# A change to a kernel

A Trainium2 kernel in Tile for eight cores. Each change is traced through the code before it is run; then its result is given, and at the end why.

## The inputs

From the reference program:

~~~python
kernel_name = 'mk_sandwich_d1_jaxref_r4_72d827'
_drawn_inputs = setup_float32
def setup_float32(seed: int=0):
    np.random.seed(seed)
    _w = jnp.asarray
    def _L0_attn_setup():
        import jax, jax.numpy as jnp
        import numpy as np
        D_MODEL = 256
        NUM_HEADS = 16
        D_H = D_MODEL // NUM_HEADS
        BATCH, SEQ = (4, 512)
        key = jax.random.key(0)
        kx, kq, kk, kv, ko = jax.random.split(key, 5)
        sigma = (2.0 / (D_MODEL + D_MODEL)) ** 0.5
        def trunc(k):
            return jax.random.truncated_normal(k, -3.0, 3.0, (D_MODEL, D_MODEL), dtype=jnp.float32) * sigma
        return {'x': jax.random.normal(kx, (BATCH, SEQ, D_MODEL), dtype=jnp.float32), 'Wq': trunc(kq), 'Wk': trunc(kk), 'Wv': trunc(kv), 'Wo': trunc(ko)}
    _L0_attn_in = _L0_attn_setup()
    def _L0_ffn_setup():
        import jax, jax.numpy as jnp
        import numpy as np
        ALPHA = 1.702
        LIMIT = 7.0
        TOP_K = 2
        key = jax.random.key(0)
        ks = jax.random.split(key, 4)
        B, S, H, E, I = (2, 256, 256, 8, 512)
        return {'hidden_states': jax.random.normal(ks[0], (B, S, H), jnp.float32), 'router_weight': jax.random.normal(ks[1], (E, H), jnp.float32), 'router_bias': jnp.zeros((E,), jnp.float32), 'gate_up_proj': jax.random.normal(ks[2], (E, H, 2 * I), jnp.float32) * 0.02, 'gate_up_bias': jnp.zeros((E, 2 * I), jnp.float32), 'down_proj': jax.random.normal(ks[3], (E, I, H), jnp.float32) * 0.02, 'down_bias': jnp.zeros((E, H), jnp.float32)}
    _L0_ffn_in = _L0_ffn_setup()
    _d = {'L0_attn_x': _L0_attn_in['x'], 'L0_attn_Wq': _L0_attn_in['Wq'], 'L0_attn_Wk': _L0_attn_in['Wk'], 'L0_attn_Wv': _L0_attn_in['Wv'], 'L0_attn_Wo': _L0_attn_in['Wo'], 'L0_ffn_router_weight': _L0_ffn_in['router_weight'], 'L0_ffn_router_bias': _L0_ffn_in['router_bias'], 'L0_ffn_gate_up_proj': _L0_ffn_in['gate_up_proj'], 'L0_ffn_gate_up_bias': _L0_ffn_in['gate_up_bias'], 'L0_ffn_down_proj': _L0_ffn_in['down_proj'], 'L0_ffn_down_bias': _L0_ffn_in['down_bias']}
    _x0 = _d['L0_attn_x']
    _d['L0_attn_x'] = jax.random.normal(jax.random.fold_in(jax.random.key(0), 1), (8, 1024, 256), dtype=_x0.dtype)
    del _x0
    return _d
def setup_float32(seed=0):
    import zlib
    import numpy as np
    out = dict(_drawn_inputs(seed))
    spreads = {'L0_ffn_router_bias': (0.0, 0.486),
     'L0_ffn_gate_up_bias': (0.0, 0.1),
     'L0_ffn_down_bias': (0.0, 0.1)}
    factors = {}
    for name, (base, spread) in spreads.items():
        noise = np.random.default_rng([zlib.crc32(name.encode()), seed]).standard_normal(out[name].shape)
        drawn = base * np.exp(spread * noise) if base else spread * noise
        out[name] = jnp.asarray(drawn.astype(out[name].dtype))
    for name, factor in factors.items():
        out[name] = (out[name] * factor).astype(out[name].dtype)
    return out
def setup_inputs():
    return {k: jnp.asarray(v).astype(jnp.bfloat16) for k, v in setup_float32(0).items()}
~~~

## The kernel

This version passes the check below.

~~~python
import concourse.bass as bass
import concourse.tile as tile
from concourse import mybir
from contextlib import ExitStack
BF = mybir.dt.bfloat16
F32 = mybir.dt.float32
U32 = mybir.dt.uint32
I32 = mybir.dt.int32
ALU = mybir.AluOpType
AF = mybir.ActivationFunctionType
PSUM = bass.MemoryType.PSUM
ET = mybir.EngineType
AXX = mybir.AxisListType.X
EPS = 1e-5
GLU2_MAX = 13.999906
G = 128
def input_shard_spec():
    return {"L0_attn_x": (("core_a", "core_b", "hbm"), None, None)}
def kernel(tc, ins, outs):
    nc = tc.nc
    x_in = ins["L0_attn_x"]
    out = outs[0]
    V_, S_, P_, T_ = nc.vector, nc.scalar, nc.gpsimd, nc.tensor
    with ExitStack() as st:
        cp = st.enter_context(tc.tile_pool(name="const", bufs=1))
        wk = st.enter_context(tc.tile_pool(name="work", bufs=2))
        ps = st.enter_context(tc.tile_pool(name="ps", bufs=1, space=PSUM))
        def psum(tag, bufs, dt=F32, n=512):
            n = n if dt == F32 else 2 * n
            return ps.tile([128, n], dt, name=tag, tag=tag, bufs=bufs)
        sc_tile = lambda dt=F32: psum("sc", 2, dt, 1024)
        at_tile = lambda dt=F32: psum("at", 1, dt)
        gu_tile = lambda dt=F32: psum("gu", 2, dt)
        o_tile = lambda: psum("o", 1)
        x_sb = cp.tile([128, 8, 256], BF, name="x_sb")
        wraw = {}
        xt_tile = lambda: wk.tile([128, 16, 256], BF, name="xt", tag="xt", bufs=1)
        wr = xt_tile()
        for i, nm in enumerate(("Wq", "Wk", "Wv", "Wo")):
            wraw[nm] = wr[:, 2 * i:2 * i + 2, :]
        def wload(eng, nm):
            eng.dma_start(out=wraw[nm], in_=ins["L0_attn_" + nm][:, :].rearrange("(a p) i -> p a i", p=128))
        def xload(eng, t, n):
            eng.dma_start(out=x_sb[:, t:t + n, :], in_=x_in[0, 128 * t:128 * (t + n), :].rearrange("(t p) f -> p t f", p=128))
        xload(nc.sync, 0, 2)
        xload(S_, 2, 2)
        wload(nc.sync, "Wq")
        wload(S_, "Wk")
        wload(nc.sync, "Wv")
        wload(S_, "Wo")
        xload(nc.sync, 4, 4)
        ones = cp.tile([128, 128], BF, name="ones")
        V_.memset(ones[:], 1.0)
        ident = cp.tile([128, 128], BF, name="ident")
        P_.affine_select(out=ident[:], in_=ones[:], pattern=[[1, 128]], compare_op=ALU.is_equal,
                         fill=0.0, base=0, channel_multiplier=-1)
        nhalf = cp.tile([128, 8], F32, name="nhalf")
        V_.memset(nhalf[:], -0.5)
        groups = [(0, 4), (4, 3)]
        xsd, ysd = [], []
        for gi, (t0, T) in enumerate(groups):
            NT = 2 * T + 7
            xsd.append(nc.dram_tensor(f"xs{gi}", [NT * G, 256], BF))
            ysd.append(nc.dram_tensor(f"ys{gi}", [NT * G, 256], BF))
        rw = cp.tile([128, 256], BF, name="rw")
        rb = cp.tile([128, 8], BF, name="rb")
        db = cp.tile([128, 256], BF, name="db")
        row0 = cp.tile([128, 128], BF, name="row0")
        upper = cp.tile([128, 128], BF, name="upper")
        iota8 = cp.tile([128, 8], F32, name="iota8")
        iota16 = cp.tile([128, 16], F32, name="iota16")
        eG = cp.tile([128, 8], F32, name="eG")
        thr = cp.tile([128, 8], F32, name="thr")
        iotap = cp.tile([128, 1], F32, name="iotap")
        is127 = cp.tile([128, 1], F32, name="is127")
        ones8 = cp.tile([128, 8], F32, name="ones8")
        eoh = cp.tile([128, 8], BF, name="eoh")
        zer = cp.tile([128, 256], BF, name="zer")
        Wg = cp.tile([128, 8, 2, 1024], BF, name="Wg")
        Wd = cp.tile([128, 8, 4, 256], BF, name="Wd")
        def late_loads():
            P_.memset(rw[:], 0.0)
            nc.sync.dma_start(out=rw[0:8, :], in_=ins["L0_ffn_router_weight"][:, :])
            P_.memset(rb[:], 0.0)
            nc.sync.dma_start(out=rb[0:1, :], in_=ins["L0_ffn_router_bias"][:].rearrange("(a e) -> a e", a=1))
            P_.memset(db[:], 0.0)
            nc.sync.dma_start(out=db[0:8, :], in_=ins["L0_ffn_down_bias"][:, :])
            V_.tensor_scalar(out=db[0:8, :], in0=db[0:8, :], scalar1=2.0, scalar2=None, op0=ALU.mult)
            P_.memset(zer[:], 0.0)
            gup = ins["L0_ffn_gate_up_proj"]
            for e in range(8):
                nc.sync.dma_start(out=Wg[:, e, :, :], in_=gup[e, :, :].rearrange("(k p) n -> p k n", p=128))
            for e in range(0, 8, 2):
                nc.sync.dma_start(out=Wd[:, e:e + 2, :, :], in_=ins["L0_ffn_down_proj"][e:e + 2, :, :].rearrange("e (k p) n -> p e k n", p=128))
            for gi, (t0, T) in enumerate(groups):
                NT = 2 * T + 7
                nc.sync.dma_start(out=xsd[gi][:, :].rearrange("(n p) f -> p n f", p=128), in_=zer[:].unsqueeze(1).to_broadcast([128, NT, 256]))
        def late_consts():
            P_.affine_select(out=row0[:], in_=ones[:], pattern=[[0, 128]], compare_op=ALU.is_equal,
                             fill=0.0, base=0, channel_multiplier=1)
            P_.affine_select(out=upper[:], in_=ones[:], pattern=[[1, 128]], compare_op=ALU.is_gt,
                             fill=0.0, base=0, channel_multiplier=-1)
            P_.iota(iota8[:], pattern=[[1, 8]], base=0, channel_multiplier=0, allow_small_or_imprecise_dtypes=True)
            P_.iota(iota16[:], pattern=[[1, 16]], base=0, channel_multiplier=0, allow_small_or_imprecise_dtypes=True)
            P_.iota(eG[:], pattern=[[G, 8]], base=0, channel_multiplier=0, allow_small_or_imprecise_dtypes=True)
            P_.iota(thr[:], pattern=[[G, 8]], base=G, channel_multiplier=0, allow_small_or_imprecise_dtypes=True)
            P_.iota(iotap[:], pattern=[[0, 1]], base=0, channel_multiplier=1, allow_small_or_imprecise_dtypes=True)
            P_.memset(ones8[:], 1.0)
            V_.tensor_scalar(out=is127[:], in0=iotap[:], scalar1=127.0, scalar2=None, op0=ALU.is_equal)
            V_.tensor_scalar(out=eoh[:], in0=iota8[:], scalar1=iotap[:], scalar2=None, op0=ALU.is_equal)
        def fold_bias():
            gup = ins["L0_ffn_gate_up_proj"]
            for q in range(2):
                bc = xt_tile()[:].rearrange("p (e a) f -> p e (a f)", e=4)
                nc.sync.dma_start(out=bc, in_=gup[4 * q:4 * q + 4, 255:256, :].rearrange("e o n -> o e n").to_broadcast([128, 4, 1024]))
                for e in range(4):
                    V_.tensor_tensor(out=Wg[:, 4 * q + e, :, :], in0=Wg[:, 4 * q + e, :, :], in1=bc[:, e, :].unsqueeze(1).to_broadcast([128, 2, 1024]), op=ALU.subtract)
                    yield
            nc.sync.dma_start(out=Wg[127:128, :, 1, :], in_=ins["L0_ffn_gate_up_bias"][:, :].rearrange("(o e) n -> o e n", o=1))
            V_.tensor_scalar(out=Wg[96:128, :, 1, 512:1024], in0=Wg[96:128, :, 1, 512:1024], scalar1=is127[96:128, :], scalar2=None, op0=ALU.add)
            yield
        def rstd_of(o, var, T):
            ve = wk.tile([128, T], F32, name="ve", tag=f"ve{T}")
            P_.tensor_scalar(out=ve[:], in0=var, scalar1=EPS, scalar2=None, op0=ALU.add)
            P_.tensor_tensor(out=o, in0=ve[:], in1=nhalf[:, 0:T], op=ALU.pow)
        def stats(src, mv_slice):
            s6 = wk.tile([128, 6], F32, name="s6", tag="s6", bufs=4)
            V_.bn_stats(out=s6[:], in_=src)
            V_.bn_aggr(out=mv_slice, in_=s6[:])
        mv = cp.tile([128, 8, 2], F32, name="mv1")
        rs1 = cp.tile([128, 8], F32, name="rs1")
        xn = cp.tile([128, 8, 256], BF, name="xn")
        xnT = cp.tile([128, 2, 1024], BF, name="xnT")
        WT = {}
        for nm in ("Wq", "Wk"):
            WT[nm] = cp.tile([128, 2, 16, 32], BF, name="T" + nm)
            V_.memset(WT[nm][:], 0.0)
        for nm in ("Wv", "Wo"):
            WT[nm] = cp.tile([128, 2, 256], BF, name="T" + nm)
        QT = [cp.tile([128, 1024], BF, name=f"QT{g}") for g in range(4)]
        KT = [cp.tile([128, 1024], BF, name=f"KT{g}") for g in range(4)]
        V = cp.tile([128, 8, 16, 32], BF, name="V")
        def ln1(t0, n):
            for t in range(t0, t0 + n):
                stats(x_sb[:, t, :], mv[:, t, :])
            rstd_of(rs1[:, t0:t0 + n], mv[:, t0:t0 + n, 1], n)
            for t in range(t0, t0 + n):
                V_.tensor_scalar(out=xn[:, t, :], in0=x_sb[:, t, :], scalar1=mv[:, t, 0:1], scalar2=rs1[:, t:t + 1],
                                 op0=ALU.subtract, op1=ALU.mult)
        def wtrans(nm):
            p = gu_tile(BF)
            for a in range(2):
                for k in range(2):
                    c = (k * 2 + a) * 128
                    T_.transpose(p[:, c:c + 128], wraw[nm][:, a, 128 * k:128 * k + 128], ident[:])
            if nm in ("Wq", "Wk"):
                V_.tensor_copy(out=WT[nm][:, :, :, 0:16], in_=p[:, 0:512].rearrange("p (k h d) -> p k h d", k=2, h=16))
            elif nm == "Wv":
                S_.copy(WT[nm][:], p[:, 0:512].rearrange("p (k o) -> p k o", k=2))
            else:
                mo = wk.tile([128, 2], F32, name="mo", tag="mo", bufs=1)
                pv = p[:, 0:512].rearrange("p (k o) -> p k o", k=2)
                V_.reduce_sum(out=mo[:], in_=pv, axis=AXX)
                V_.tensor_scalar(out=mo[:], in0=mo[:], scalar1=1.0 / 256, scalar2=None, op0=ALU.mult)
                for k in range(2):
                    V_.tensor_scalar(out=WT[nm][:, k, :], in0=pv[:, k, :], scalar1=mo[:, k:k + 1], scalar2=None, op0=ALU.subtract)
        def xtrans(hf):
            p = sc_tile(BF)
            for k in range(2):
                for t in range(4):
                    c = k * 1024 + 128 * t
                    T_.transpose(p[:, c:c + 128], xn[:, 4 * hf + t, 128 * k:128 * k + 128], ident[:])
            V_.tensor_copy(out=xnT[:, :, 512 * hf:512 * hf + 512], in_=p[:].rearrange("p (k q) -> p k q", k=2)[:, :, 0:512])
        def proj(hf, g):
            q = slice(512 * hf, 512 * hf + 512)
            for nm, dst in (("Wq", QT), ("Wk", KT)):
                p = gu_tile()
                for k in range(2):
                    T_.matmul(p[:], lhsT=WT[nm][:, k, 4 * g:4 * g + 4, :].rearrange("p a b -> p (a b)"), rhs=xnT[:, k, q], start=k == 0, stop=k == 1)
                if nm == "Wq" or hf == 1:
                    V_.tensor_copy(out=dst[g][:, q], in_=p[:])
                else:
                    S_.copy(dst[g][:, q], p[:])
        def vproj(t):
            p = at_tile()
            for u in range(2):
                for k in range(2):
                    T_.matmul(p[:, 256 * u:256 * u + 256], lhsT=xnT[:, k, 128 * (t + u):128 * (t + u) + 128], rhs=WT["Wv"][:, k, :],
                              start=k == 0, stop=k == 1)
            V_.tensor_copy(out=V[:, t:t + 2, :, 0:16], in_=p[:].rearrange("p (u h d) -> p u h d", u=2, h=16))
        ln1(0, 2)
        ln1(2, 2)
        wtrans("Wq")
        wtrans("Wk")
        xtrans(0)
        proj(0, 0)
        wtrans("Wv")
        P_.memset(V[:, 0:4, :, :], 0.0)
        P_.memset(V[:, 0:4, :, 16:17], 1.0)
        vproj(0)
        vproj(2)
        late_loads()
        for g in range(1, 4):
            proj(0, g)
        rwT = cp.tile([128, 2, 8], BF, name="rwT")
        x1 = cp.tile([128, 8, 256], F32, name="x1")
        h = cp.tile([128, 8, 256], BF, name="h")
        hT = cp.tile([128, 2, 1024], BF, name="hT")
        oTs = {q0: cp.tile([128, 4, n], BF, name=f"oT{q0}") for q0, n in ((0, 512), (512, 384), (896, 128))}
        def attn(q0, nq):
            w = 512 if nq > 256 else nq
            nkp = 512 // w
            oT = oTs[q0]
            nkb = (q0 + nq) // 128
            lag = []
            def pv(g, op, P, kbs, kb0):
                for kb in kbs:
                    lo = max(0, 128 * kb - q0)
                    for j in range(4):
                        T_.matmul(op[32 * j:32 * j + 32, lo:nq], lhsT=V[:, kb, 4 * g + j, :], rhs=P[:, j, kb - kb0, lo:nq],
                                  start=kb == 0, stop=kb == nkb - 1, tile_position=(0, 32 * j))
                if kbs[-1] == nkb - 1:
                    V_.tensor_copy(out=oT[:, g, :], in_=op[:, 0:nq])
            for g in range(4):
                op = o_tile()
                for kb0 in range(0, nkb, nkp):
                    kbs = list(range(kb0, min(nkb, kb0 + nkp)))
                    Pf = wk.tile([128, 2048], BF, name="P", tag="P", bufs=3)
                    P = Pf[:, 0:nkp * 4 * nq].rearrange("p (a k q) -> p a k q", k=nkp, a=4)
                    lo = max(0, 128 * kb0 - q0)
                    for h0 in (0, 2):
                        s = sc_tile()
                        sv = s[:].rearrange("p (a k q) -> p a k q", k=nkp, a=2)
                        for kb in kbs:
                            for j in (h0, h0 + 1):
                                T_.matmul(sv[:, j - h0, kb - kb0, lo:nq], lhsT=KT[g][32 * j:32 * j + 32, 128 * kb:128 * kb + 128],
                                          rhs=QT[g][32 * j:32 * j + 32, q0 + lo:q0 + nq], start=True, stop=True, tile_position=(32 * j, 0))
                        S_.activation(P[:, h0:h0 + 2, 0:len(kbs), lo:nq], sv[:, :, 0:len(kbs), lo:nq], AF.Exp, scale=0.25)
                        if h0 == 0:
                            yield
                    for kb in kbs:
                        lo = max(0, 128 * kb - q0)
                        if 128 * kb >= q0:
                            P_.affine_select(out=P[:, :, kb - kb0, lo:lo + 128], in_=P[:, :, kb - kb0, lo:lo + 128],
                                             pattern=[[0, 4], [1, 128]], compare_op=ALU.is_ge, fill=0.0, base=0, channel_multiplier=-1)
                    lag.append((g, op, P, kbs, kb0))
                    if len(lag) > 1:
                        pv(*lag.pop(0))
                    yield
            while lag:
                pv(*lag.pop(0))
            yield
        def post(q0, nq):
            T = nq // 128
            oT = oTs[q0]
            for ta in range(0, T, 2):
                n = min(2, T - ta)
                tt = q0 // 128 + ta
                pt = gu_tile if ta else at_tile
                p = pt(BF)
                for u in range(n):
                    for g in range(4):
                        T_.transpose(p[:, 512 * u + 128 * g:512 * u + 128 * g + 128], oT[:, g, 128 * (ta + u):128 * (ta + u) + 128], ident[:])
                pv = p[:, 0:512 * n].rearrange("p (h d) -> p h d", d=32)
                rc = wk.tile([128, 16 * n], F32, name="rc", tag=f"rc{n}")
                V_.reciprocal(out=rc[:], in_=pv[:, :, 16])
                on = wk.tile([128, 16 * n, 16], BF, name="on", tag=f"on{n}")
                V_.tensor_tensor(out=on[:], in0=pv[:, :, 0:16], in1=rc[:].unsqueeze(2).to_broadcast([128, 16 * n, 16]), op=ALU.mult)
                yield
                p2 = pt(BF)
                for u in range(n):
                    for k in range(2):
                        T_.transpose(p2[:, 256 * u + 128 * k:256 * u + 128 * k + 128], on[:, 16 * u + 8 * k:16 * u + 8 * k + 8, :].rearrange("p a b -> p (a b)"), ident[:])
                onT = wk.tile([128, 256 * n], BF, name="onT", tag=f"onT{n}")
                V_.tensor_copy(out=onT[:], in_=p2[:, 0:256 * n])
                yield
                p3 = pt()
                mv2 = wk.tile([128, n, 2], F32, name="mv2", tag=f"mv2_{n}")
                for u in range(n):
                    for k in range(2):
                        T_.matmul(p3[:, 256 * u:256 * u + 256], lhsT=onT[:, 256 * u + 128 * k:256 * u + 128 * k + 128], rhs=WT["Wo"][:, k, :], start=k == 0, stop=k == 1)
                for u in range(n):
                    stats(p3[:, 256 * u:256 * u + 256], mv2[:, u, :])
                r = wk.tile([128, n], F32, name="r1", tag=f"r1{n}")
                rstd_of(r[:], mv2[:, :, 1], n)
                mv3 = wk.tile([128, n, 2], F32, name="mv3", tag=f"mv3_{n}")
                for u in range(n):
                    V_.scalar_tensor_tensor(out=x1[:, tt + u, :], in0=p3[:, 256 * u:256 * u + 256], scalar=r[:, u:u + 1], in1=x_sb[:, tt + u, :],
                                            op0=ALU.mult, op1=ALU.add)
                    stats(x1[:, tt + u, :], mv3[:, u, :])
                r2 = wk.tile([128, n], F32, name="r2", tag=f"r2{n}")
                rstd_of(r2[:], mv3[:, :, 1], n)
                for u in range(n):
                    V_.tensor_scalar(out=h[:, tt + u, :], in0=x1[:, tt + u, :], scalar1=mv3[:, u, 0:1], scalar2=r2[:, u:u + 1], op0=ALU.subtract, op1=ALU.mult)
                p4 = pt(BF)
                for u in range(n):
                    for k in range(2):
                        T_.transpose(p4[:, 256 * k + 128 * u:256 * k + 128 * u + 128], h[:, tt + u, 128 * k:128 * k + 128], ident[:])
                V_.tensor_copy(out=hT[:, :, 128 * tt:128 * tt + 128 * n], in_=p4[:, 0:512].rearrange("p (k q) -> p k q", k=2)[:, :, 0:128 * n])
                V_.memset(h[:, tt:tt + n, 255:256], 1.0)
                yield
        def route(t0, T):
            lg = at_tile()
            for t in range(T):
                o = lg[:, 8 * t:8 * t + 8]
                for k in range(2):
                    T_.matmul(o, lhsT=hT[:, k, 128 * (t0 + t):128 * (t0 + t) + 128], rhs=rwT[:, k, :], start=k == 0, stop=False)
                T_.matmul(o, lhsT=row0[:], rhs=rb[:], start=False, stop=True)
            ls = cp.tile([128, T, 8], F32, name=f"ls{t0}")
            V_.tensor_copy(out=ls[:], in_=lg[:, 0:8 * T].rearrange("p (t e) -> p t e", t=T))
            mx = cp.tile([128, T, 8], F32, name=f"mx{t0}")
            mi = cp.tile([128, T, 8], U32, name=f"mi{t0}")
            for t in range(T):
                V_.max(out=mx[:, t, :], in_=ls[:, t, :])
                V_.max_index(out=mi[:, t, :], in_max=mx[:, t, :], in_values=ls[:, t, :])
            i12 = cp.tile([128, 2, T], F32, name=f"i12{t0}")
            V_.tensor_copy(out=i12[:], in_=mi[:, :, 0:2].rearrange("p t c -> p c t"))
            M = cp.tile([128, 2, T, 8], F32, name=f"M{t0}")
            for c in range(2):
                V_.tensor_tensor(out=M[:, c, :, :], in0=iota8[:].unsqueeze(1).to_broadcast([128, T, 8]),
                                 in1=i12[:, c, :].unsqueeze(2).to_broadcast([128, T, 8]), op=ALU.is_equal)
            dl = cp.tile([128, T, 8], F32, name=f"dl{t0}")
            V_.tensor_tensor(out=dl[:], in0=mx[:], in1=mx[:, :, 0:1].to_broadcast([128, T, 8]), op=ALU.subtract)
            ex = cp.tile([128, T, 8], F32, name=f"ex{t0}")
            S_.activation(ex[:], dl[:], AF.Exp)
            sm = cp.tile([128, T], F32, name=f"sm{t0}")
            V_.reduce_sum(out=sm[:], in_=ex[:], axis=AXX)
            V_.tensor_scalar(out=sm[:], in0=sm[:], scalar1=2.0, scalar2=None, op0=ALU.mult)
            w = cp.tile([128, 2, T], F32, name=f"w{t0}")
            V_.reciprocal(out=w[:, 0, :], in_=sm[:])
            V_.tensor_tensor(out=w[:, 1, :], in0=w[:, 0, :], in1=ex[:, :, 1], op=ALU.mult)
            return M, w
        def slots(t0, T, M):
            ND = 2 * T - 1
            mb = cp.tile([128, T, 8], BF, name=f"mb{t0}")
            V_.tensor_tensor(out=mb[:], in0=M[:, 0, :, :], in1=M[:, 1, :, :], op=ALU.add)
            p = at_tile()
            for t in range(T):
                for tp in range(t):
                    T_.matmul(p[:, 8 * t:8 * t + 8], lhsT=ones[:], rhs=mb[:, tp, :], start=tp == 0, stop=False)
                T_.matmul(p[:, 8 * t:8 * t + 8], lhsT=upper[:], rhs=mb[:, t, :], start=t == 0, stop=True)
            for t in range(T):
                T_.matmul(p[:, 8 * T:8 * T + 8], lhsT=ones[:], rhs=mb[:, t, :], start=t == 0, stop=t == T - 1)
            R = cp.tile([128, T + 1, 8], F32, name=f"R{t0}")
            V_.tensor_copy(out=R[:], in_=p[:, 0:8 * T + 8].rearrange("p (t e) -> p t e", e=8))
            ovm = cp.tile([128, 8, T - 1], F32, name=f"ovm{t0}")
            V_.tensor_tensor(out=ovm[:], in0=R[:, T, :].unsqueeze(2).to_broadcast([128, 8, T - 1]),
                             in1=thr[:, 0:T - 1].unsqueeze(1).to_broadcast([128, 8, T - 1]), op=ALU.is_gt)
            ov = cp.tile([128, 8], F32, name=f"ov{t0}")
            V_.reduce_sum(out=ov[:], in_=ovm[:], axis=AXX)
            inc = cp.tile([128, 8], F32, name=f"inc{t0}")
            V_.tensor_tensor_scan(out=inc[:], data0=ones8[:], data1=ov[:], initial=0.0, op0=ALU.mult, op1=ALU.add)
            jm = cp.tile([128, ND, 8], F32, name=f"jm{t0}")
            V_.tensor_tensor(out=jm[:], in0=iota16[:, 0:ND].unsqueeze(2).to_broadcast([128, ND, 8]),
                             in1=inc[:].unsqueeze(1).to_broadcast([128, ND, 8]), op=ALU.is_ge)
            ej = cp.tile([128, ND], F32, name=f"ej{t0}")
            V_.reduce_sum(out=ej[:], in_=jm[:], axis=AXX)
            eji = cp.tile([128, ND], I32, name=f"eji{t0}")
            V_.tensor_scalar(out=eji[:], in0=ej[:], scalar1=7.0, scalar2=None, op0=ALU.min)
            de = cp.tile([128, 8], F32, name=f"de{t0}")
            V_.tensor_tensor(out=de[:], in0=inc[:], in1=ov[:], op=ALU.subtract)
            V_.tensor_scalar(out=de[:], in0=de[:], scalar1=float(G), scalar2=float(7 * G), op0=ALU.mult, op1=ALU.add)
            V_.tensor_tensor(out=de[:], in0=de[:], in1=eG[:], op=ALU.subtract)
            sm = cp.tile([128, T, 8], F32, name=f"slm{t0}")
            V_.scalar_tensor_tensor(out=sm[:], in0=R[:, 0:T, :], scalar=float(G), in1=de[:].unsqueeze(1).to_broadcast([128, T, 8]), op0=ALU.is_ge, op1=ALU.mult)
            V_.tensor_tensor(out=sm[:], in0=sm[:], in1=R[:, 0:T, :], op=ALU.add)
            V_.tensor_tensor(out=sm[:], in0=sm[:], in1=eG[:].unsqueeze(1).to_broadcast([128, T, 8]), op=ALU.add)
            ms = cp.tile([128, 2, T, 8], F32, name=f"ms{t0}")
            for c in range(2):
                V_.tensor_tensor(out=ms[:, c, :, :], in0=M[:, c, :, :], in1=sm[:], op=ALU.mult)
            sl = cp.tile([128, 2 * T], F32, name=f"sl{t0}")
            V_.reduce_sum(out=sl[:], in_=ms[:].rearrange("p c t e -> p (c t) e"), axis=AXX)
            idx = cp.tile([128, 2 * T], U32, name=f"idx{t0}")
            V_.tensor_copy(out=idx[:], in_=sl[:])
            eohd = cp.tile([128, ND], BF, name=f"eohd{t0}")
            V_.tensor_scalar(out=eohd[:], in0=ej[:], scalar1=7.0, scalar2=iotap[:], op0=ALU.min, op1=ALU.is_equal)
            return idx, eji, eohd
        def expert_up(xT, e, alloc, pool_mul):
            pr = alloc()
            for half in range(2):
                for m in range(4):
                    o = pr[half][:, 128 * m:128 * m + 128]
                    c = half * 512 + 128 * m
                    for k in range(2):
                        lw = Wg[:, e, k, c:c + 128] if isinstance(e, int) else Wg[:, bass.ds(e, 1), k, c:c + 128]
                        T_.matmul(o, lhsT=lw, rhs=xT[:, k, :], start=k == 0, stop=k == 1)
                if half == 0:
                    yield
            th = wk.tile([128, 512], BF, name="th", tag="th")
            S_.activation(th[:], pr[0], AF.Tanh, scale=0.851)
            a = wk.tile([128, 512], BF, name="a", tag="a")
            V_.scalar_tensor_tensor(out=a[:], in0=th[:], scalar=1.0, in1=pr[0], op0=ALU.add, op1=ALU.mult)
            u1 = wk.tile([128, 512], BF, name="u1", tag="u1")
            V_.tensor_scalar(out=u1[:], in0=pr[1], scalar1=-6.0, scalar2=8.0, op0=ALU.max, op1=ALU.min)
            act = wk.tile([128, 4, 128], BF, name="act", tag="act", bufs=3)
            av = act[:].rearrange("p a b -> p (a b)")
            if pool_mul:
                V_.tensor_scalar(out=a[:], in0=a[:], scalar1=GLU2_MAX, scalar2=None, op0=ALU.min)
                P_.tensor_tensor(out=av, in0=a[:], in1=u1[:], op=ALU.mult)
            else:
                V_.scalar_tensor_tensor(out=av, in0=a[:], scalar=GLU2_MAX, in1=u1[:], op0=ALU.min, op1=ALU.mult)
            return act
        def expert_down(act, e, eo, o):
            for k in range(4):
                rw_ = Wd[:, e, k, :] if isinstance(e, int) else Wd[:, bass.ds(e, 1), k, :]
                T_.matmul(o, lhsT=act[:, k, :], rhs=rw_, start=k == 0, stop=False)
            T_.matmul(o, lhsT=eo.to_broadcast([128, 128]), rhs=db[:], start=False, stop=True)
        res = cp.tile([128, 8, 256], BF, name="res")
        def finish(y, tt, n):
            mv4 = wk.tile([128, n, 2], F32, name="mv4", tag=f"mv4{n}")
            for u in range(n):
                stats(y[:, u, :], mv4[:, u, :])
            r = wk.tile([128, n], F32, name="r4", tag=f"r4{n}")
            rstd_of(r[:], mv4[:, :, 1], n)
            for u in range(n):
                ln = wk.tile([128, 256], F32, name="ln", tag="ln")
                V_.tensor_scalar(out=ln[:], in0=y[:, u, :], scalar1=mv4[:, u, 0:1], scalar2=r[:, u:u + 1], op0=ALU.subtract, op1=ALU.mult)
                V_.tensor_tensor(out=res[:, tt + u, :], in0=ln[:], in1=x1[:, tt + u, :], op=ALU.add)
        def gu_pair():
            a, b = gu_tile(), gu_tile()
            return a[:], b[:]
        def sparse(gi):
            t0, T = groups[gi]
            NT = 2 * T + 7
            xs, ys = xsd[gi], ysd[gi]
            M, w = route(t0, T)
            yield
            idx, eji, eohd = slots(t0, T, M)
            prev = []
            for t in range(T):
                for c in range(2):
                    i = P_.indirect_dma_start(out=xs[:, :], out_offset=bass.IndirectOffsetOnAxis(ap=idx[:, c * T + t:c * T + t + 1], axis=0),
                                              in_=h[:, t0 + t, :], in_offset=None)
                    for q in prev:
                        tc.declare_no_dep(i.ins, q.ins, reason="the slots of different assignments differ")
                    prev.append(i)
            xt = xt_tile()
            for j in range(0, NT, 4):
                n = min(4, NT - j)
                nc.sync.dma_start(out=xt[:, j:j + n, :], in_=xs[G * j:G * (j + n), :].rearrange("(n p) f -> p n f", p=128))
            _, vs = nc.values_load_multi_w_load_instructions(eji[0:1, 0:NT - 8], engines=[ET.PE], min_val=0, max_val=7)
            yield
            xTs = {}
            def trans(j):
                if j >= NT:
                    return
                n = min(2, NT - j)
                p = at_tile(BF)
                for u in range(n):
                    for k in range(2):
                        T_.transpose(p[:, 256 * u + 128 * k:256 * u + 128 * k + 128], xt[:, j + u, 128 * k:128 * k + 128], ident[:])
                xT = wk.tile([128, 2, 2, 128], BF, name="xT", tag="xT")
                S_.copy(xT[:, 0:n, :, :].rearrange("p u a b -> p (u a b)"), p[:, 0:256 * n])
                for u in range(n):
                    xTs[j + u] = xT[:, u, :, :]
            def back(j, act, e, eo):
                p = at_tile()
                expert_down(act, e, eo, p[:, 0:256])
                yt = wk.tile([128, 256], BF, name="yt", tag="yt", bufs=3)
                if j % 2:
                    V_.tensor_copy(out=yt[:], in_=p[:, 0:256])
                else:
                    S_.copy(yt[:], p[:, 0:256])
                nc.sync.dma_start(out=ys[G * j:G * j + G, :], in_=yt[:])
            pend = []
            trans(0)
            for j in range(NT):
                if j % 2 == 0:
                    trans(j + 2)
                e = j if j < 8 else vs[j - 8]
                eo = eoh[:, j:j + 1] if j < 8 else eohd[:, j - 8:j - 7]
                act = yield from expert_up(xTs.pop(j), e, gu_pair, True)
                yield
                pend.append((j, act, e, eo))
                if len(pend) > 1:
                    back(*pend.pop(0))
                    yield
            back(*pend.pop(0))
            yield
            for ta in range(0, T, 2):
                n = min(2, T - ta)
                y = wk.tile([128, n, 256], F32, name="y", tag=f"y{n}", bufs=1)
                for u in range(n):
                    t = ta + u
                    gt = wk.tile([128, 2, 256], BF, name="gt", tag="gt")
                    for c in range(2):
                        P_.indirect_dma_start(out=gt[:, c, :], out_offset=None, in_=ys[:, :],
                                              in_offset=bass.IndirectOffsetOnAxis(ap=idx[:, c * T + t:c * T + t + 1], axis=0))
                    V_.tensor_scalar(out=gt[:, 0, :], in0=gt[:, 0, :], scalar1=w[:, 0, t:t + 1], scalar2=None, op0=ALU.mult)
                    V_.scalar_tensor_tensor(out=y[:, u, :], in0=gt[:, 1, :], scalar=w[:, 1, t:t + 1], in1=gt[:, 0, :], op0=ALU.mult, op1=ALU.add)
                finish(y, t0 + ta, n)
            yield
        def dense(tt):
            M, w = route(tt, 1)
            wd = cp.tile([128, 8], F32, name="wd")
            V_.tensor_scalar(out=wd[:], in0=M[:, 0, 0, :], scalar1=w[:, 0, 0:1], scalar2=None, op0=ALU.mult)
            V_.scalar_tensor_tensor(out=wd[:], in0=M[:, 1, 0, :], scalar=w[:, 1, 0:1], in1=wd[:], op0=ALU.mult, op1=ALU.add)
            y = cp.tile([128, 1, 256], F32, name="yd")
            xT = cp.tile([128, 2, 128], BF, name="xTd")
            p = at_tile(BF)
            for k in range(2):
                T_.transpose(p[:, 128 * k:128 * k + 128], h[:, tt, 128 * k:128 * k + 128], ident[:])
            V_.tensor_copy(out=xT[:].rearrange("p a b -> p (a b)"), in_=p[:, 0:256])
            def sc_pair():
                s = sc_tile()
                return s[:, 0:512], s[:, 512:1024]
            def back(e, act):
                p = at_tile()
                expert_down(act, e, eoh[:, e:e + 1], p[:, 0:256])
                if e == 0:
                    V_.tensor_scalar(out=y[:, 0, :], in0=p[:, 0:256], scalar1=wd[:, e:e + 1], scalar2=None, op0=ALU.mult)
                else:
                    V_.scalar_tensor_tensor(out=y[:, 0, :], in0=p[:, 0:256], scalar=wd[:, e:e + 1], in1=y[:, 0, :], op0=ALU.mult, op1=ALU.add)
            pend = []
            for e in range(8):
                act = yield from expert_up(xT, e, sc_pair, False)
                pend.append((e, act))
                yield
                if len(pend) > 1:
                    back(*pend.pop(0))
                    yield
            back(*pend.pop(0))
            finish(y, tt, 1)
            send(tt, 1)
            yield
        def send(t0, T):
            ev = cp.tile([128, 8, T * 256], BF, name=f"every{t0}")
            with tc.collective(replica_groups=[list(range(8))], shared_outs=[ev[:]], sems=1) as cc:
                (recv,) = cc.sems
                cc.remote_dma_broadcast_einops(ev[:], res[:, t0:t0 + T, :].rearrange("p t f -> p (t f)"), remote_sem=recv, repeat="R p f -> S p R f")
                cc.wait_inc(recv, 16, acquire=[ev[:]])
            for r0 in range(0, 8, 4):
                for t in range(T):
                    nc.sync.dma_start(out=out[r0:r0 + 4, 128 * (t0 + t):128 * (t0 + t) + 128, :].rearrange("r p f -> p r f"),
                                      in_=ev[:, r0:r0 + 4, 256 * t:256 * t + 256])
        def side0():
            ln1(4, 4)
            xtrans(1)
            P_.memset(V[:, 4:8, :, :], 0.0)
            P_.memset(V[:, 4:8, :, 16:17], 1.0)
            late_consts()
            wtrans("Wo")
            p = gu_tile(BF)
            for k in range(2):
                T_.transpose(p[:, 128 * k:128 * k + 128], rw[:, 128 * k:128 * k + 128], ident[:])
            V_.tensor_copy(out=rwT[:], in_=p[:, 0:256].rearrange("p (k e) -> p k e", k=2)[:, :, 0:8])
            yield
            for g in range(4):
                proj(1, g)
                yield
            vproj(4)
            yield
            vproj(6)
            yield
            yield from fold_bias()
        def chain(*gs):
            for g in gs:
                yield from g
        def run(g):
            for _ in g:
                pass
        def weave(main, side, num, den):
            c = 0
            for _ in main:
                c += num
                while c >= den:
                    c -= den
                    next(side, None)
        s0 = side0()
        weave(attn(0, 512), s0, 1, 3)
        run(s0)
        run(post(0, 512))
        s1 = sparse(0)
        next(s1)
        next(s1)
        weave(attn(512, 384), s1, 1, 1)
        run(post(512, 384))
        s2 = sparse(1)
        next(s2)
        next(s2)
        weave(attn(896, 128), s1, 1, 1)
        run(post(896, 128))
        run(s1)
        s3 = dense(7)
        weave(s2, s3, 1, 3)
        send(0, 4)
        send(4, 3)
        run(s3)
~~~

## The check

Each version is built for the chip and then run in the instruction-level simulator with its race detector on. The run must end, and the outputs must be finite and agree with the reference within bounds. A version can fail by a data race, a semaphore race, a deadlock, NaN or inf, wrong values, a read of memory that it has not written, or a refusal by the build. The simulator fills memory that was never written with NaN and refuses most reads of bytes that still belong to an earlier tile. Tile gives a tile its slot at its first write; tiles of one tag take their slots in the order in which the code first writes them, while other ready work may be reordered; a deadlock over slots is found when the kernel is built.

## Change 1, to the kernel above

~~~diff
--- before.py
+++ after.py
@@ -56,7 +56,7 @@
                          fill=0.0, base=0, channel_multiplier=-1)
         nhalf = cp.tile([128, 8], F32, name="nhalf")
         V_.memset(nhalf[:], -0.5)
-        groups = [(0, 4), (4, 3)]
+        groups = [(1, 3), (4, 3)]
         xsd, ysd = [], []
         for gi, (t0, T) in enumerate(groups):
             NT = 2 * T + 7
@@ -78,6 +78,8 @@
         zer = cp.tile([128, 256], BF, name="zer")
         Wg = cp.tile([128, 8, 2, 1024], BF, name="Wg")
         Wd = cp.tile([128, 8, 4, 256], BF, name="Wd")
+        bcs = []
+        gup = ins["L0_ffn_gate_up_proj"]
         def late_loads():
             P_.memset(rw[:], 0.0)
             nc.sync.dma_start(out=rw[0:8, :], in_=ins["L0_ffn_router_weight"][:, :])
@@ -87,9 +89,11 @@
             nc.sync.dma_start(out=db[0:8, :], in_=ins["L0_ffn_down_bias"][:, :])
             V_.tensor_scalar(out=db[0:8, :], in0=db[0:8, :], scalar1=2.0, scalar2=None, op0=ALU.mult)
             P_.memset(zer[:], 0.0)
-            gup = ins["L0_ffn_gate_up_proj"]
-            for e in range(8):
-                nc.sync.dma_start(out=Wg[:, e, :, :], in_=gup[e, :, :].rearrange("(k p) n -> p k n", p=128))
+            for q in range(2):
+                for e in range(4 * q, 4 * q + 4):
+                    nc.sync.dma_start(out=Wg[:, e, :, :], in_=gup[e, :, :].rearrange("(k p) n -> p k n", p=128))
+                bcs.append(xt_tile()[:].rearrange("p (e a) f -> p e (a f)", e=4))
+                nc.sync.dma_start(out=bcs[q], in_=gup[4 * q:4 * q + 4, 255:256, :].rearrange("e o n -> o e n").to_broadcast([128, 4, 1024]))
             for e in range(0, 8, 2):
                 nc.sync.dma_start(out=Wd[:, e:e + 2, :, :], in_=ins["L0_ffn_down_proj"][e:e + 2, :, :].rearrange("e (k p) n -> p e k n", p=128))
             for gi, (t0, T) in enumerate(groups):
@@ -109,19 +113,17 @@
             V_.tensor_scalar(out=is127[:], in0=iotap[:], scalar1=127.0, scalar2=None, op0=ALU.is_equal)
             V_.tensor_scalar(out=eoh[:], in0=iota8[:], scalar1=iotap[:], scalar2=None, op0=ALU.is_equal)
         def fold_bias():
-            gup = ins["L0_ffn_gate_up_proj"]
             for q in range(2):
-                bc = xt_tile()[:].rearrange("p (e a) f -> p e (a f)", e=4)
-                nc.sync.dma_start(out=bc, in_=gup[4 * q:4 * q + 4, 255:256, :].rearrange("e o n -> o e n").to_broadcast([128, 4, 1024]))
                 for e in range(4):
-                    V_.tensor_tensor(out=Wg[:, 4 * q + e, :, :], in0=Wg[:, 4 * q + e, :, :], in1=bc[:, e, :].unsqueeze(1).to_broadcast([128, 2, 1024]), op=ALU.subtract)
+                    (P_ if e == 3 else V_).tensor_tensor(out=Wg[:, 4 * q + e, :, :], in0=Wg[:, 4 * q + e, :, :],
+                                                         in1=bcs[q][:, e, :].unsqueeze(1).to_broadcast([128, 2, 1024]), op=ALU.subtract)
                     yield
             nc.sync.dma_start(out=Wg[127:128, :, 1, :], in_=ins["L0_ffn_gate_up_bias"][:, :].rearrange("(o e) n -> o e n", o=1))
             V_.tensor_scalar(out=Wg[96:128, :, 1, 512:1024], in0=Wg[96:128, :, 1, 512:1024], scalar1=is127[96:128, :], scalar2=None, op0=ALU.add)
             yield
         def rstd_of(o, var, T):
             ve = wk.tile([128, T], F32, name="ve", tag=f"ve{T}")
-            P_.tensor_scalar(out=ve[:], in0=var, scalar1=EPS, scalar2=None, op0=ALU.add)
+            V_.tensor_scalar(out=ve[:], in0=var, scalar1=EPS, scalar2=None, op0=ALU.add)
             P_.tensor_tensor(out=o, in0=ve[:], in1=nhalf[:, 0:T], op=ALU.pow)
         def stats(src, mv_slice):
             s6 = wk.tile([128, 6], F32, name="s6", tag="s6", bufs=4)
@@ -206,7 +208,7 @@
         x1 = cp.tile([128, 8, 256], F32, name="x1")
         h = cp.tile([128, 8, 256], BF, name="h")
         hT = cp.tile([128, 2, 1024], BF, name="hT")
-        oTs = {q0: cp.tile([128, 4, n], BF, name=f"oT{q0}") for q0, n in ((0, 512), (512, 384), (896, 128))}
+        oTs = {q0: cp.tile([128, 4, n], BF, name=f"oT{q0}") for q0, n in ((0, 128), (128, 384), (512, 384), (896, 128))}
         def attn(q0, nq):
             w = 512 if nq > 256 else nq
             nkp = 512 // w
@@ -416,6 +418,9 @@
                 ln = wk.tile([128, 256], F32, name="ln", tag="ln")
                 V_.tensor_scalar(out=ln[:], in0=y[:, u, :], scalar1=mv4[:, u, 0:1], scalar2=r[:, u:u + 1], op0=ALU.subtract, op1=ALU.mult)
                 V_.tensor_tensor(out=res[:, tt + u, :], in0=ln[:], in1=x1[:, tt + u, :], op=ALU.add)
+        def sc_pair():
+            s = sc_tile()
+            return s[:, 0:512], s[:, 512:1024]
         def gu_pair():
             a, b = gu_tile(), gu_tile()
             return a[:], b[:]
@@ -490,20 +495,17 @@
                     V_.scalar_tensor_tensor(out=y[:, u, :], in0=gt[:, 1, :], scalar=w[:, 1, t:t + 1], in1=gt[:, 0, :], op0=ALU.mult, op1=ALU.add)
                 finish(y, t0 + ta, n)
             yield
-        def dense(tt):
+        def dense(tt, alloc, pool_mul):
             M, w = route(tt, 1)
-            wd = cp.tile([128, 8], F32, name="wd")
+            wd = cp.tile([128, 8], F32, name=f"wd{tt}")
             V_.tensor_scalar(out=wd[:], in0=M[:, 0, 0, :], scalar1=w[:, 0, 0:1], scalar2=None, op0=ALU.mult)
             V_.scalar_tensor_tensor(out=wd[:], in0=M[:, 1, 0, :], scalar=w[:, 1, 0:1], in1=wd[:], op0=ALU.mult, op1=ALU.add)
-            y = cp.tile([128, 1, 256], F32, name="yd")
-            xT = cp.tile([128, 2, 128], BF, name="xTd")
+            y = cp.tile([128, 1, 256], F32, name=f"yd{tt}")
+            xT = cp.tile([128, 2, 128], BF, name=f"xTd{tt}")
             p = at_tile(BF)
             for k in range(2):
                 T_.transpose(p[:, 128 * k:128 * k + 128], h[:, tt, 128 * k:128 * k + 128], ident[:])
             V_.tensor_copy(out=xT[:].rearrange("p a b -> p (a b)"), in_=p[:, 0:256])
-            def sc_pair():
-                s = sc_tile()
-                return s[:, 0:512], s[:, 512:1024]
             def back(e, act):
                 p = at_tile()
                 expert_down(act, e, eoh[:, e:e + 1], p[:, 0:256])
@@ -513,7 +515,7 @@
                     V_.scalar_tensor_tensor(out=y[:, 0, :], in0=p[:, 0:256], scalar=wd[:, e:e + 1], in1=y[:, 0, :], op0=ALU.mult, op1=ALU.add)
             pend = []
             for e in range(8):
-                act = yield from expert_up(xT, e, sc_pair, False)
+                act = yield from expert_up(xT, e, alloc, pool_mul)
                 pend.append((e, act))
                 yield
                 if len(pend) > 1:
@@ -566,23 +568,26 @@
                 while c >= den:
                     c -= den
                     next(side, None)
-        s0 = side0()
-        weave(attn(0, 512), s0, 1, 3)
+        s0 = chain(post(0, 128), side0())
+        run(attn(0, 128))
+        weave(attn(128, 384), s0, 1, 1)
         run(s0)
-        run(post(0, 512))
-        s1 = sparse(0)
-        next(s1)
-        next(s1)
-        weave(attn(512, 384), s1, 1, 1)
+        run(post(128, 384))
+        sB = sparse(0)
+        next(sB)
+        next(sB)
+        f = chain(dense(0, gu_pair, False), sB)
+        weave(attn(512, 384), f, 1, 1)
         run(post(512, 384))
-        s2 = sparse(1)
-        next(s2)
-        next(s2)
-        weave(attn(896, 128), s1, 1, 1)
+        sC = sparse(1)
+        next(sC)
+        next(sC)
+        weave(attn(896, 128), f, 1, 1)
         run(post(896, 128))
-        run(s1)
-        s3 = dense(7)
-        weave(s2, s3, 1, 3)
+        run(f)
+        f = dense(7, sc_pair, False)
+        weave(sC, f, 1, 2)
         send(0, 4)
         send(4, 3)
-        run(s3)
+        run(f)
+        send(7, 1)
~~~

### Trace

1. The diff in order.
   - `groups` becomes `[(1, 3), (4, 3)]`, which sets the sizes of `xsd`/`ysd` and the index ranges.
   - `late_loads` now takes two `xt` tiles into `bcs` (tag `xt`, bufs=1) and loads them on `nc.sync` between the `Wg` loads. `fold_bias` only consumes them, with expert 3 of each half on `P_`.
   - `rstd_of` moves the EPS add from `P_` to `V_`.
   - `oTs` gets keys 0 (128 columns), 128 (384), 512 (384) and 896 (128).
   - `sc_pair` is hoisted. `dense` takes `alloc` and `pool_mul`, and its tiles are named by `tt`.
   - The tail reorders the streams. `post(0, 128)` is chained before `side0()`, `dense(0, ...)` is new, and `send(7, 1)` is added after the final `run(f)`.

2. Groups. With T=3, NT = 2*3+7 = 13, down from 15 for the old first group. `xt[:, j:j+n]` runs j = 0, 4, 8, 12 with n = 4, 4, 4, 1, inside 16. ND = 5 and NT-8 = 5, so `vs[j - 8]` for j = 8..12 uses indices 0..4. The index bounds hold.

3. `bcs`. Can the single `xt` slot lock up? The tiles of the tag are written in the order `wr`, `bcs[0]`, `bcs[1]`, then the two `xt` of `sparse`.
   - `bcs[0]` needs every reader of `wr` done, the last being `wtrans("Wo")` inside `side0`. That takes PE, `ident`, a `gu` tile and the Wo load, which is issued early. None of these sits behind the blocked `bcs[0]` load.
   - `bcs[1]` needs the four subtracts with q=0, which read `Wg[:, 0..3]`, loaded ahead of `bcs[0]`, and `bcs[0]` itself.
   - Behind them on `nc.sync` are `Wd` and the zero fill of `xs`, first needed by `dense` and `sparse`. `rw`, `rb` and `db` were issued earlier.
   
   No cycle appears from these lines.

4. The Pool subtract. `Wg` and `bcs` are both in SBUF, so GpSimd may read them; the Trainium skill (PSUM) only bars it from PSUM. `rstd_of` on `V_` reads `var` in SBUF and writes `ve`, and `P_` then takes the power. Tile orders the cross-engine pair. Both operands are legal.

5. Attention shapes.
   - `attn(0, 128)`: w=128, nkp=4, nkb=1, `kbs=[0]`. The `s` view is 2*4*128 = 1024 and `Pf` is 4*4*128 = 2048, and only k=0 is written and read. The mask covers lo=0..128.
   - `attn(128, 384)`: w=512, nkp=1, nkb=4. kb=0 is unmasked with lo=0; kb=1 has lo=0 and is masked; kb=3 has lo=256, columns 256..384. The start at kb=0 covers all 384 columns, and the heads lie in separate quadrants.
   - The `QT`/`KT` columns 0..511 come from `proj(0, g)`, and `V[:, 0:4]` from `vproj(0)` and `vproj(2)`, all written before.
   
   The four `oT` tiles sum to 1024 columns, as the three did.

6. The new order of `post(0, 128)`. The line is `s0 = chain(post(0, 128), side0())`, and `weave(attn(128, 384), s0, 1, 1)` advances it once per yield of the main stream.
   - First `next`: T=1, ta=0, n=1, `pt = at_tile`. Transposes of `oTs[0]`, the reciprocal and `on`, then a yield. `oTs[0]` was written by `run(attn(0, 128))`.
   - Second `next`: `p2`, `onT`, a yield.
   - Third `next`: `T_.matmul(p3[...], lhsT=onT[...], rhs=WT["Wo"][:, k, :], ...)`.
   
   Who has written `WT["Wo"]` by then?

7. The writers of `WT["Wo"]`. The tile is made by `WT[nm] = cp.tile([128, 2, 256], BF, name="T" + nm)` in the loop over Wv and Wo. Unlike the loop over Wq and Wk, it carries no `V_.memset`. The only other writes are in `wtrans`, in the `else` branch: `V_.tensor_scalar(out=WT[nm][:, k, :], in0=pv[:, k, :], ...)`.
   
   The calls in the setup are `wtrans("Wq")`, `wtrans("Wk")` and `wtrans("Wv")`. `wtrans("Wo")` appears once, in the body of `side0`, after `late_consts()`. No hunk touches `side0` or adds another call.

8. Does any of `side0` run before the third `next`? `chain` does `yield from g` in sequence, and `side0` is a generator whose body does not start until `post(0, 128)` is exhausted. `post(0, 128)` yields three times, and the matmul is traced on the way to the third yield. `side0` begins on the fourth `next`. So the matmul reading `WT["Wo"]` is traced before any instruction that writes it.
   
   Before the change `weave(attn(0, 512), s0, 1, 3)` and `run(s0)` finished `side0` before `run(post(0, 512))`, which closed this read; that order is gone.

9. Can dependency tracking repair it? Tile derives read-after-write edges from the accesses in trace order, so a later write is seen as a write after this read. It would be held behind the matmul, not ahead of it. The tile also has no slot yet, because the slot comes with the first write. The bytes read are never written before the read on any schedule.

10. Consequences. The read covers `WT["Wo"][:, 0, :]` and `[:, 1, :]`, all 128 partitions by 256 bf16. If it executed, NaN fill would flow through `p3` into `x1`, `h` and the result for tile 0. How the builder treats a reader that precedes the slot's first write is not in the printed lines.

11. Remaining places, briefly.
    - `dense` keeps its own `send(tt, 1)`, so tile 0 is sent as `every0` with 256 columns and again by `send(0, 4)` with 1024 columns under the same name. The slot takes the larger size, and the values agree. `send(7, 1)` likewise happens twice with equal data. This is redundant work; no wrong byte shows.
    - `dense(0, gu_pair, False)` uses two `gu` tiles of 512 fp32 each, one bank apiece, and is chained before `sB` rather than interleaved with it.
    - The route names are `ls0`, `ls1`, `ls4` and `ls7`, all distinct.
    - `rwT` and `eoh` are written in `side0`, which `run(s0)` finishes before `sparse(0)`.

12. Weighing. The unwritten `WT["Wo"]` read is certain, independent of timing, and comes early, before any expert work or collective. The doubled sends are harmless by comparison. The forecast is a failure on a read of memory never written; a NaN report or a stop at build are the less likely faces of the same fault.

Verdict before the run: it reads memory that it has not written, or goes out of bounds (chance of passing: 4 in 100).

### Result

The version read memory that it had not written, or went out of bounds.

~~~text
concourse.bass_interp.WorkerFailure: Worker process crashed during simulation: 1 (exit code 1), 2 (exit code 1), 3 (exit code 1), 4 (exit code 1), 5 (exit code 1), 6 (exit code 1), 7 (exit code 1), 8 (exit code 1)
Worker 1 raised RuntimeError: Attempt to read data for sbuf tensor TWo_143 (id: 34) accessed memory that's uninitialized
(The other workers' errors are in this exception's `raised`, and on stderr.)
~~~

## Trying a fix

Steps 6 to 9 found this: `TWo_143` is `WT["Wo"]`, unwritten when `post(0, 128)` multiplies by it, on all eight workers. The repair supplies `wtrans("Wo")` before `late_loads()`, which also precedes `bcs`. The leftover `send(tt, 1)` goes, since the tail's sends cover tiles 0 and 7.

~~~diff
--- before.py
+++ after.py
@@ -202,4 +202,5 @@
         vproj(0)
         vproj(2)
+        wtrans("Wo")
         late_loads()
         for g in range(1, 4):
@@ -524,5 +525,4 @@
             back(*pend.pop(0))
             finish(y, tt, 1)
-            send(tt, 1)
             yield
         def send(t0, T):
@@ -542,5 +542,4 @@
             P_.memset(V[:, 4:8, :, 16:17], 1.0)
             late_consts()
-            wtrans("Wo")
             p = gu_tile(BF)
             for k in range(2):
~~~

Both halves of `WT["Wo"]` are now written before any `post` reads them, and the last reader of `wr` comes before `bcs[0]` takes the `xt` slot. Tile 0 leaves once in `send(0, 4)` and tile 7 once in `send(7, 1)`, so no output is lost. No tile is added. What remains is a second fault hidden by the early stop, perhaps in the `gu` sharing or the Pool subtract, and it looks unlikely. Chance of passing: 86 in 100.

The patched version passed the check.

The run confirms that the early `wtrans("Wo")` cures the fault on the simulator; it was not run on a chip. Dropping `send(tt, 1)` was no part of the cure and not tested alone; it gives up tile 0's early send. By the code's order, a call just before `run(attn(0, 128))` would also put the write ahead of the read (not run).

## Why change 1 failed

The rule is that a read traced ahead of every write of its tile gets no edge that could supply the data; the later write waits for the read instead. It comes from the code's order, since `chain` exhausts one generator before the next one's body starts. Before the change `run(s0)` finished `side0` ahead of `run(post(0, 512))`. A chip would be harmed too: by the code's order, tile 0's projection would multiply by whatever SBUF held (not run).

The trace in hindsight. The forecast was right, and by the true cause. Steps 6 to 8 decided it, and they hold. Step 1 is loose in one place: the load of `bcs[1]` comes after the last `Wg` load, not between two of them. Step 11 holds on the shared name: `send` uses `cp`, with bufs=1, so `every0` is one slot, sized to the larger of its two successive tiles. That both sends carry equal data holds too, since `res` for tile 0 is written once. The patched version drops the inner send, so its run does not test the doubled ones. Step 10's open doubt is settled: the build accepted the early reader, and the simulator refused the read.

To carry over. When a change traces a consumer earlier than before, list every tile the consumer reads and find its first writer in the new trace order. A writer in code that is traced later, such as the body of a later generator in a `chain`, cannot supply the read.
